# Recommendation model: embedding lookups, pairwise dot products, three dense layers

A Trainium2 kernel in raw Bass, and a series of changes to it. Each change is traced through the code, then its result is given.

The kernel embeds 26 categorical features for 512 samples: sixteen tables are gathered by Pool with indirect DMAs into `e_rows` and transposed by the tensor engine, and ten are looked up as one-hot matmuls against tables split into high and low parts. Per tile of 128 samples the tensor engine forms Gram products, and ACT and the vector engine copy them to `dots`, which are flipped, packed into `band` and transposed back. Three dense layers follow, in two halves of 256 samples. The PSUM buffers `look` and `late` have two banks each and `gram` has two halves of two banks; the lists `LOOK_ORDER` and `LATE_ORDER` number every use of a `look` or `late` bank, and `look_on_act` and `late_on_act` name the engine whose count marks it as emptied. Semaphore counts derived from these lists order the engines.

## The inputs

The reference program's inputs, by name, type and shape:

~~~text
r_dense_features: float32 [512, 128]
ids: int32 [512, 26]
tbl_0: float32 [12500, 128]
tbl_1: float32 [1000, 128]
tbl_2: float32 [1250, 128]
tbl_3: float32 [12500, 128]
tbl_4: float32 [125000, 128]
tbl_5: float32 [1250, 128]
tbl_6: float32 [12500, 128]
tbl_7: float32 [12500, 128]
tbl_8: float32 [1250, 128]
tbl_9: float32 [1000, 128]
tbl_10: float32 [1000, 128]
tbl_11: float32 [1000, 128]
tbl_12: float32 [1250, 128]
tbl_13: float32 [1250, 128]
tbl_14: float32 [1250, 128]
tbl_15: float32 [1000, 128]
tbl_16: float32 [1250, 128]
tbl_17: float32 [12500, 128]
tbl_18: float32 [1250, 128]
tbl_19: float32 [1250, 128]
tbl_20: float32 [1250, 128]
tbl_21: float32 [1000, 128]
tbl_22: float32 [1000, 128]
tbl_23: float32 [1250, 128]
tbl_24: float32 [1250, 128]
tbl_25: float32 [1000, 128]
W_top1: float32 [607, 512]
b_top1: float32 [512]
W_top2: float32 [512, 256]
b_top2: float32 [256]
W_top3: float32 [256, 1]
~~~

## The kernel

This version passes the check below.

~~~python
import concourse.bass as bass
from concourse import mybir
from contextlib import ExitStack
F32 = mybir.dt.float32
F32R = mybir.dt.float32r
I32 = mybir.dt.int32
ACT = mybir.ActivationFunctionType
ALU = mybir.AluOpType
P = 128
B = 512
TILES = B // P
ROWS = [12500, 1000, 1250, 12500, 125000, 1250, 12500, 12500, 1250, 1000, 1000, 1000, 1250,
        1250, 1250, 1000, 1250, 12500, 1250, 1250, 1250, 1000, 1000, 1250, 1250, 1000]
NTAB = len(ROWS)
NF = NTAB + 1
SLOTS = 32
ONE_HOT = [1, 9, 10, 11, 2, 15, 5, 21, 22, 25]
GATHERED = [f for f in range(NTAB) if f not in ONE_HOT]
KP = P
CHUNKS = [-(-ROWS[f] // P) for f in ONE_HOT]
MAXC = max(CHUNKS)
CHUNK0 = [sum(CHUNKS[:i]) for i in range(len(ONE_HOT) + 1)]
NOH, NG = len(ONE_HOT), len(GATHERED)
SLOT_FEATURE = [0] + [f + 1 for f in GATHERED] + [f + 1 for f in ONE_HOT]
GROUP = 4
GROUPS = [list(range(a, min(a + GROUP, NG))) for a in range(0, NG, GROUP)]
NGR = len(GROUPS)
NG_COL = NF
QUADS = P // 32
Q = P // QUADS
CHUNK_Q = 8
NCH = Q // CHUNK_Q
FLAT_W = NF - 1
FLAT = NF * FLAT_W
BAND = 14
BAND_ROWS = NF
NBAND = BAND_ROWS * BAND
KT, KR = 3, 9 * BAND
ONE_AT = NBAND - BAND
assert KT * KR == NBAND and BAND_ROWS * NF - BAND < FLAT + BAND
def band_pair(n):
    if n >= ONE_AT:
        return (NF - 1, n - ONE_AT - 1) if n > ONE_AT else None
    row, e = divmod(n, BAND)
    return divmod(NF * (row + 1) - BAND + e, FLAT_W)
HALVES, HB = 2, B // 2
H1, H2 = 512, 256
N1, N2 = H1 // P, H2 // P
K1 = KT + 1
OH_RING, IDS_RING = 8, 4
WARM_UP = 9
def pair_rows_of_w1():
    rows, seen = [], set()
    for k in range(KT):
        for pair in [band_pair(n) for n in range(k * KR, (k + 1) * KR)] + [None] * (P - KR):
            row = None
            if pair and pair[0] != pair[1]:
                i, j = sorted(SLOT_FEATURE[s] for s in pair)
                if (i, j) not in seen:
                    seen.add((i, j))
                    row = P + i * NF - i * (i + 1) // 2 + (j - i - 1)
            rows.append(row)
    assert len(seen) == NF * (NF - 1) // 2
    return rows
BIAS_ROW = ONE_AT // KR * P + ONE_AT % KR
ACT_CHUNK = [(i, c) for i in range(NOH) for c in ((4, 8) if CHUNKS[i] > 8 else (5,))]
DVE_CHUNK = [(i, c) for i in range(NOH) for c in range(CHUNKS[i]) if (i, c) not in ACT_CHUNK]
def chunks_made(chunks, i):
    return len([k for k in chunks if k[0] <= i])
PIECES = [[(0, 4), (4, CHUNKS[0])]] + [[(0, c)] for c in CHUNKS[1:]]
def pieces_split(i, c=None):
    return sum(len(p) for p in PIECES[:i]) + len([p for p in PIECES[i] if c is None or p[0] <= c])
ALL_GROUPS = [(t, g) for t in range(TILES) for g in range(NGR)]
FIRST_TABLE = 1
EARLY = ALL_GROUPS[:NOH - FIRST_TABLE]
REST = {t: [(t, g) for g in range(NGR) if (t, g) not in EARLY] for t in range(TILES)}
AFTER_TABLES = [g for t in range(TILES) for g in REST[t]]
assert len(AFTER_TABLES) == 7
BESIDE_GRAM = {0: [None, None, AFTER_TABLES[0], None], 1: [None, AFTER_TABLES[1], None, None],
               2: [AFTER_TABLES[3], None, None, AFTER_TABLES[4]], 3: []}
AFTER_DENSE, AFTER_LAYER2, LAST_GROUPS = AFTER_TABLES[2:3], AFTER_TABLES[5:6], AFTER_TABLES[6:]
def looks(ks):
    return [("group", *k) for k in ks if k]
LOOK_ORDER = [("dense",)] + looks(EARLY) + looks(BESIDE_GRAM[0]) + looks(BESIDE_GRAM[1])
LOOK_ORDER += [("turn", 0)] + looks(AFTER_DENSE) + [("turn", 1)] + looks(BESIDE_GRAM[2])
LOOK_ORDER += [("layer2", 0, n) for n in range(N2)] + looks(AFTER_LAYER2) + [("turn", 2)] + looks(LAST_GROUPS)
LOOK_ORDER += [("turn", 3)] + [("layer2", 1, n) for n in range(N2)]
LOOK = {what: n for n, what in enumerate(LOOK_ORDER)}
assert FIRST_TABLE == 1 and all(("group", *k) in LOOK for k in ALL_GROUPS)
def look_on_act(what):
    return what[0] == "layer2" or (what[0] == "group" and what[2] % 2 == 1)
LOOK_ACT = [w for w in LOOK_ORDER if look_on_act(w)]
LOOK_DVE = [w for w in LOOK_ORDER if not look_on_act(w)]
LATE_ORDER = [("table", i) for i in range(NOH)]
for _h in range(HALVES):
    LATE_ORDER += [("layer1", _h, 0), ("layer1", _h, 1), ("layer3", _h)]
LATE = {what: n for n, what in enumerate(LATE_ORDER)}
def late_on_act(what):
    return what[0] == "table"
LATE_ACT = [w for w in LATE_ORDER if late_on_act(w)]
LATE_DVE = [w for w in LATE_ORDER if not late_on_act(w)]
ROWS_OUT = 3 * 32 + NF
def build(nc, dense, ids_rows, ids_bcast, tables, padded, w1, w2, b2, w3, out):
    with ExitStack() as ctx:
        def sb(name, shape, dt=F32):
            return ctx.enter_context(nc.sbuf_tensor(name, shape, dt))
        def sem(name):
            return ctx.enter_context(nc.semaphore(name))
        idx = sb("idx", [P, TILES, NTAB], I32)
        ids = sb("ids", [P, IDS_RING, B], I32)
        row0 = {c: sb(f"row_of_partition_{c}", [P, c]) for c in sorted(set(CHUNKS))}
        x_rows = sb("x_rows", [P, TILES, P])
        e_rows = sb("e_rows", [P, 2, NG, P])
        table = sb("table", [P, 2, MAXC, P])
        table_hi = sb("table_hi", [P, 2, MAXC, P], F32R)
        table_lo = sb("table_lo", [P, 2, MAXC, P], F32R)
        onehot = sb("onehot", [P, OH_RING, B], F32R)
        distance = sb("distance", [P, 2, B])
        eT = sb("eT", [P, B, SLOTS])
        x_hi = sb("x_hi", [P, B], F32R)
        x_lo = sb("x_lo", [P, B], F32R)
        dots = sb("dots", [P, 2, NG_COL, Q])
        flip = sb("flip", [P, NG_COL, Q])
        flat = sb("flat", [P, NF - BAND + NF * (BAND_ROWS - 1)])
        band = sb("band", [P, 2, NBAND])
        pT_hi = sb("pT_hi", [P, KT, HB], F32R)
        pT_lo = sb("pT_lo", [P, KT, HB], F32R)
        w1_raw = sb("w1_raw", [P, K1 + 1, H1])
        w1_hi = sb("w1_hi", [P, K1, H1], F32R)
        w1_lo = table_lo[:, :, :, :].rearrange("p a c d -> p (a c d)")[:, 0:K1 * H1].rearrange(
            "p (k n) -> p k n", n=H1)
        w2_raw = sb("w2_raw", [P, N1, H2])
        w2_hi = sb("w2_hi", [P, N1, H2], F32R)
        w2_lo = onehot[:, 4:6, :].rearrange("p a (k n) -> p (a k) n", n=H2)
        w3_sb = sb("w3_sb", [P, N2])
        b2_sb = sb("b2_sb", [P, N2])
        h1_hi = onehot[:, 0:2, :].rearrange("p a (k b) -> p (a k) b", b=HB)
        h1_lo = onehot[:, 2:4, :].rearrange("p a (k b) -> p (a k) b", b=HB)
        h2 = sb("h2", [P, N2, HB])
        y = sb("y", [1, B])
        ident = sb("ident", [P, P])
        one_col = sb("one_col", [P, P])
        look = ctx.enter_context(nc.psum_tensor("look", [P, 2, B], F32))
        gram = ctx.enter_context(nc.psum_tensor("gram", [P, 2, CHUNK_Q, P], F32))
        late = ctx.enter_context(nc.psum_tensor("late", [P, 2, B], F32))
        idx_in = sem("idx_in")
        ids_in = [sem(f"ids_in{k}") for k in range(IDS_RING)]
        table0_in = [sem(f"table0_in{k}") for k in range(2)]
        table_in = [sem(f"table_in{k}") for k in range(2)]
        x_in = sem("x_in")
        w_in = sem("w_in")
        rows_in = [[sem(f"rows_in{t}_{g}") for g in range(NGR)] for t in range(TILES)]
        y_out = sem("y_out")
        ident_ready = sem("ident_ready")
        row0_ready = sem("row0_ready")
        pads_ready = sem("pads_ready")
        hi_ready = sem("hi_ready")
        lo_ready = sem("lo_ready")
        distance_ready = sem("distance_ready")
        dots_zero = sem("dots_zero")
        flip_ready = sem("flip_ready")
        flat_ready = sem("flat_ready")
        band_ready = sem("band_ready")
        band_one = sem("band_one")
        act_warm = sem("act_warm")
        onehot_act = sem("onehot_act")
        onehot_dve = sem("onehot_dve")
        onehot_used = sem("onehot_used")
        look_full = sem("look_full")
        look_act = sem("look_act")
        look_dve = sem("look_dve")
        x_hi_ready = sem("x_hi_ready")
        w_sum = sem("w_sum")
        w_hi = sem("w_hi")
        w_lo = sem("w_lo")
        gram_full = sem("gram_full")
        dots_act = sem("dots_act")
        dots_dve = sem("dots_dve")
        late_full = sem("late_full")
        late_act = sem("late_act")
        late_dve = sem("late_dve")
        pT_hi_ready = sem("pT_hi_ready")
        h1_hi_ready = sem("h1_hi_ready")
        block = ctx.enter_context(nc.Block())
        def wait_look_done(eng, what):
            if look_on_act(what):
                eng.wait_ge(look_act, LOOK_ACT.index(what) + 1)
            else:
                eng.wait_ge(look_dve, LOOK_DVE.index(what) + 1)
        def wait_look_full(eng, what):
            eng.wait_ge(look_full, LOOK[what] + 1)
        def wait_late_done(eng, what):
            if late_on_act(what):
                eng.wait_ge(late_act, LATE_ACT.index(what) + 1)
            else:
                eng.wait_ge(late_dve, LATE_DVE.index(what) + 1)
        def wait_late_full(eng, what):
            eng.wait_ge(late_full, LATE[what] + 1)
        def wait_onehot_free(eng, free):
            if free < 0:
                return
            k = max(a for a in range(NOH) if CHUNK0[a] <= free)
            if free == CHUNK0[k + 1] - 1:
                wait_late_full(eng, ("table", k))
            else:
                eng.wait_ge(onehot_used, free + 1 - k)
        @block.sync
        def _(sp):
            def load_table(i):
                c = CHUNKS[i]
                if i >= 2:
                    sp.wait_ge(lo_ready, pieces_split(i - 2))
                sp.dma_start(table[0:KP, i % 2, 0:c, :],
                             padded[i].rearrange("(p c) d -> p c d", c=c)).then_inc(table_in[i % 2], 16)
            def load_ids(i):
                if i >= IDS_RING:
                    sp.wait_ge(onehot_dve, chunks_made(DVE_CHUNK, i - IDS_RING))
                    sp.wait_ge(onehot_act, chunks_made(ACT_CHUNK, i - IDS_RING))
                sp.dma_start(ids[:, i % IDS_RING, :], ids_bcast[ONE_HOT[i]:ONE_HOT[i] + 1, :].to_broadcast([P, B])
                             ).then_inc(ids_in[i % IDS_RING], 16)
            load_ids(0)
            for k, (a, c) in enumerate(PIECES[0]):
                sp.dma_start(table[0:KP, 0, a:c, :], padded[0].rearrange(
                    "(p c) d -> p c d", c=CHUNKS[0])[:, a:c, :]).then_inc(table0_in[k], 16)
            load_ids(1)
            load_table(1)
            sp.dma_start(x_rows[:, :, :], dense.rearrange("(t p) d -> p t d", p=P)).then_inc(x_in, 16)
            load_ids(2)
            load_ids(3)
            for i in range(2, NOH):
                load_table(i)
                if i + 2 < NOH:
                    load_ids(i + 2)
                if i == NOH - 1:
                    sp.dma_start(w1_raw[:, :, :], w1).then_inc(w_in, 16)
                    sp.dma_start(w2_raw[:, :, :], w2).then_inc(w_in, 16)
                    sp.dma_start(b2_sb[:, :], b2).then_inc(w_in, 16)
                    sp.dma_start(w3_sb[:, :], w3).then_inc(w_in, 16)
            wait_late_done(sp, ("layer3", HALVES - 1))
            sp.dma_start(out, y[:, :]).then_inc(y_out, 16)
            sp.wait_ge(y_out, 16)
        @block.gpsimd
        def _(pool):
            for c in sorted(row0):
                pool.iota(row0[c][:, :], pattern=[[1, c]], base=0, channel_multiplier=c,
                          allow_small_or_imprecise_dtypes=True).then_inc(row0_ready, 1)
            pool.memset(one_col[:, :], 1.0).then_inc(ident_ready, 1)
            pool.wait_ge(ident_ready, 1)
            pool.affine_select(out=ident[:, :], in_=one_col[:, :], compare_op=ALU.is_equal, fill=0.0,
                               base=0, pattern=[[-1, P]], channel_multiplier=1).then_inc(ident_ready, 1)
            pool.wait_ge(idx_in, 16)
            for t, g in ALL_GROUPS:
                if t >= 2:
                    wait_look_full(pool, ("group", t - 2, g))
                for s in GROUPS[g]:
                    f = GATHERED[s]
                    pool.indirect_dma_start(
                        out=e_rows[:, t % 2, s, :], out_offset=None, in_=tables[f][:, :],
                        in_offset=bass.IndirectOffsetOnAxis(ap=idx[:, t, f:f + 1], axis=0)
                    ).then_inc(rows_in[t][g], 16)
        eT_flat = eT[:, :, :].rearrange("d b s -> d (b s)")
        @block.tensor
        def _(pe):
            def look_bank(what):
                n = LOOK[what]
                if n >= 2:
                    wait_look_done(pe, LOOK_ORDER[n - 2])
                return look[:, n % 2, :]
            def late_bank(what):
                n = LATE[what]
                if n >= 2:
                    wait_late_done(pe, LATE_ORDER[n - 2])
                return late[:, n % 2, :]
            def turn_dense():
                pe.wait_ge(ident_ready, 2)
                pe.wait_ge(x_in, 16)
                bank = look_bank(("dense",))
                for t in range(TILES):
                    last = pe.transpose(bank[:, t * P:(t + 1) * P], x_rows[:, t, :], ident[:, :])
                last.then_inc(look_full, 1)
            def one_hot_product(i):
                bank = late_bank(("table", i))
                for c in range(CHUNKS[i]):
                    if c in [a for a, _ in PIECES[i]]:
                        pe.wait_ge(hi_ready, pieces_split(i, c))
                        pe.wait_ge(lo_ready, pieces_split(i, c))
                    if (i, c) in ACT_CHUNK:
                        pe.wait_ge(onehot_act, ACT_CHUNK.index((i, c)) + 1)
                    else:
                        pe.wait_ge(onehot_dve, DVE_CHUNK.index((i, c)) + 1)
                    hot = onehot[0:KP, (CHUNK0[i] + c) % OH_RING, :]
                    pe.matmul(bank, table_hi[0:KP, i % 2, c, :], hot, start=c == 0, stop=False)
                    last = pe.matmul(bank, table_lo[0:KP, i % 2, c, :], hot, start=False, stop=c == CHUNKS[i] - 1)
                    if c < CHUNKS[i] - 1:
                        last.then_inc(onehot_used, 1)
                last.then_inc(late_full, 1)
            def turn_group(t, g):
                bank = look_bank(("group", t, g))
                pe.wait_ge(rows_in[t][g], 16 * len(GROUPS[g]))
                for k, s in enumerate(GROUPS[g]):
                    last = pe.transpose(bank[:, k * P:(k + 1) * P], e_rows[:, t % 2, s, :], ident[:, :])
                last.then_inc(look_full, 1)
            def gram_tile(t):
                upto = LOOK["group", t, NGR - 1]
                if t == 0:
                    wait_late_done(pe, ("table", NOH - 1))
                    pe.wait_ge(pads_ready, 1)
                pe.wait_ge(look_act, len([w for w in LOOK_ACT if LOOK[w] <= upto]))
                pe.wait_ge(look_dve, len([w for w in LOOK_DVE if LOOK[w] <= upto]))
                for c in range(NCH):
                    n = t * NCH + c
                    if n >= 2:
                        pe.wait_ge(dots_act, n - 1)
                        pe.wait_ge(dots_dve, n - 1)
                    for q in range(CHUNK_Q):
                        b = t * P + (c * CHUNK_Q + q) * QUADS
                        last = pe.matmul(gram[0:ROWS_OUT, n % 2, q, 0:QUADS * NG_COL],
                                         eT_flat[:, b * SLOTS:b * SLOTS + ROWS_OUT],
                                         eT[:, b:b + QUADS, 0:NG_COL], start=True, stop=True)
                    last.then_inc(gram_full, 1)
                    if c < len(BESIDE_GRAM[t]) and BESIDE_GRAM[t][c]:
                        turn_group(*BESIDE_GRAM[t][c])
            def turn_pairs(t):
                bank = look_bank(("turn", t))
                pe.wait_ge(band_ready, 2 * (t + 1))
                for k in range(KT):
                    last = pe.transpose(bank[0:KR, k * P:(k + 1) * P], band[:, t % 2, k * KR:(k + 1) * KR], ident[:, :])
                last.then_inc(look_full, 1)
            def layer1_out(bank, n):
                return bank[:, (n % 2) * HB:(n % 2 + 1) * HB]
            def layer1_dense(h):
                if h == 0:
                    pe.wait_ge(w_hi, K1)
                    pe.wait_ge(w_lo, K1)
                cols = slice(h * HB, (h + 1) * HB)
                for i in range(2):
                    bank = late_bank(("layer1", h, i))
                    for n in (2 * i, 2 * i + 1):
                        o, rows = layer1_out(bank, n), slice(n * P, (n + 1) * P)
                        pe.matmul(o, w1_hi[:, KT, rows], x_hi[:, cols], start=n % 2 == 0, stop=False,
                                  skip_group_check=True)
                        pe.matmul(o, w1_lo[:, KT, rows], x_hi[:, cols], start=False, stop=False,
                                  skip_group_check=True)
                        pe.matmul(o, w1_hi[:, KT, rows], x_lo[:, cols], start=False, stop=False,
                                  skip_group_check=True)
            def layer1_pairs(h):
                def products(i, weights, pairs, last_of_bank):
                    bank = late[:, LATE["layer1", h, i] % 2, :]
                    for n in (2 * i, 2 * i + 1):
                        rows = slice(n * P, (n + 1) * P)
                        for k in range(KT):
                            for w in weights:
                                last = pe.matmul(layer1_out(bank, n), w[0:KR, k, rows], pairs[0:KR, k, :], start=False,
                                                 stop=last_of_bank and k == KT - 1, skip_group_check=True)
                    return last
                for i in range(2):
                    if i == 0:
                        pe.wait_ge(pT_hi_ready, 2 * (h + 1))
                    products(i, (w1_hi, w1_lo), pT_hi, False)
                    if i == 0:
                        wait_look_done(pe, ("turn", 2 * h + 1))
                    products(i, (w1_hi,), pT_lo, True).then_inc(late_full, 1)
            def layer2(h):
                if h == 0:
                    pe.wait_ge(w_hi, K1 + N1)
                    pe.wait_ge(w_lo, K1 + N1)
                banks = [look_bank(("layer2", h, n)) for n in range(N2)]
                def step(n, k):
                    o = banks[n][:, 0:HB]
                    rows = slice(n * P, (n + 1) * P)
                    pe.matmul(o, w2_hi[:, k, rows], h1_hi[:, k, :], start=k == 0, stop=False)
                    pe.matmul(o, w2_hi[:, k, rows], h1_lo[:, k, :], start=False, stop=False)
                    return pe.matmul(o, w2_lo[:, k, rows], h1_hi[:, k, :], start=False, stop=k == N1 - 1)
                wait_late_done(pe, ("layer1", h, 0))
                for n in range(N2):
                    for k in (0, 1):
                        step(n, k)
                wait_late_done(pe, ("layer1", h, 1))
                for n in range(N2):
                    for k in (2, 3):
                        last = step(n, k)
                    last.then_inc(look_full, 1)
            def layer3(h):
                bank = late_bank(("layer3", h))
                for k in range(N2):
                    wait_look_done(pe, ("layer2", h, k))
                    last = pe.matmul(bank[0:1, 0:HB], w3_sb[:, k:k + 1], h2[:, k, :], start=k == 0, stop=k == N2 - 1)
                last.then_inc(late_full, 1)
            def groups(ks):
                for k in ks:
                    turn_group(*k)
            pe.wait_ge(ident_ready, 2)
            for _ in range(WARM_UP):
                pe.matmul(gram[:, 0, 0, :], ident[:, :], ident[:, :], start=True, stop=True)
            for i in range(NOH):
                one_hot_product(i)
                if i >= FIRST_TABLE:
                    turn_group(*EARLY[i - FIRST_TABLE])
                else:
                    turn_dense()
            gram_tile(0)
            gram_tile(1)
            turn_pairs(0)
            layer1_dense(0)
            groups(AFTER_DENSE)
            turn_pairs(1)
            layer1_pairs(0)
            gram_tile(2)
            layer2(0)
            groups(AFTER_LAYER2)
            turn_pairs(2)
            layer3(0)
            layer1_dense(1)
            groups(LAST_GROUPS)
            gram_tile(3)
            turn_pairs(3)
            layer1_pairs(1)
            layer2(1)
            layer3(1)
        def group_copy(eng, copy, t, g, done):
            what = ("group", t, g)
            n = len(GROUPS[g])
            wait_look_full(eng, what)
            s = 1 + GROUPS[g][0]
            copy(eT[:, t * P:(t + 1) * P, s:s + n],
                 look[:, LOOK[what] % 2, 0:n * P].rearrange("d (f b) -> d b f", f=n)).then_inc(done, 1)
        def dots_copy(copy, t, c, j):
            n = t * NCH + c
            rows = slice(32 * j, min(32 * j + 32, ROWS_OUT))
            q0 = c * CHUNK_Q
            return copy(dots[rows, t % 2, :, q0:q0 + CHUNK_Q],
                        gram[rows, n % 2, :, j * NG_COL:(j + 1) * NG_COL].rearrange("f q g -> f g q"))
        def turned(t):
            cols = slice(t % 2 * P, (t % 2 + 1) * P)
            src = look[0:KR, LOOK["turn", t] % 2, 0:KT * P].rearrange("p (k j q) -> p k j q", k=KT, j=QUADS)
            return [src] + [x[0:KR, :, cols].rearrange("p k (q j) -> p k j q", j=QUADS) for x in (pT_hi, pT_lo)]
        def w_piece(k):
            if k < K1:
                return w1_raw[:, k, :], w1_hi[:, k, :], w1_lo[:, k, :]
            return w2_raw[:, k - K1, :], w2_hi[:, k - K1, :], w2_lo[:, k - K1, :]
        @block.scalar
        def _(act):
            def copy(dst, src):
                return act.activation(dst, src, ACT.Copy)
            def split_hi(i):
                if i >= 2:
                    wait_late_full(act, ("table", i - 2))
                for k, (a, c) in enumerate(PIECES[i]):
                    if i == 0:
                        act.wait_ge(table0_in[k], 16)
                    else:
                        act.wait_ge(table_in[i % 2], 16 * (i // 2 + i % 2))
                    copy(table_hi[0:KP, i % 2, a:c, :], table[0:KP, i % 2, a:c, :]).then_inc(hi_ready, 1)
            def one_hot(i, c):
                n = ACT_CHUNK.index((i, c))
                free = CHUNK0[i] + c - OH_RING
                act.activation(distance[0:KP, n % 2, :], ids[0:KP, i % IDS_RING, :], ACT.Abs,
                               bias=row0[CHUNKS[i]][0:KP, c:c + 1], scale=-1.0).then_inc(distance_ready, 1)
                wait_onehot_free(act, free)
                act.wait_ge(distance_ready, n + 1)
                act.activation(onehot[0:KP, (free + OH_RING) % OH_RING, :], distance[0:KP, n % 2, :], ACT.Relu,
                               bias=1.0, scale=-1.0).then_inc(onehot_act, 1)
            def table_copy(i):
                wait_late_full(act, ("table", i))
                copy(eT[:, :, 1 + NG + i], late[:, LATE["table", i] % 2, :]).then_inc(late_act, 1)
            act.dma_start(idx[:, :, :], ids_rows).then_inc(idx_in, 16)
            act.wait_ge(band_one, 1)
            copy(distance[0:1, 0, 0:1], band[0:1, 0, ONE_AT:ONE_AT + 1]).then_inc(act_warm, 1)
            act.wait_ge(row0_ready, len(row0))
            split_hi(0)
            def groups(ks):
                for k in ks:
                    if look_on_act(("group", *k)):
                        group_copy(act, copy, *k, look_act)
            def one_hots(i):
                act.wait_ge(ids_in[i % IDS_RING], 16 * (i // IDS_RING + 1))
                for a, c in ACT_CHUNK:
                    if a == i:
                        one_hot(i, c)
            act.wait_ge(act_warm, 1)
            one_hots(0)
            for i in range(NOH):
                if i + 1 < NOH:
                    split_hi(i + 1)
                if i == 1:
                    wait_look_full(act, ("dense",))
                    bank = look[:, LOOK["dense",] % 2, :]
                    copy(eT[:, :, 0], bank)
                    copy(x_hi[:, :], bank).then_inc(x_hi_ready, 1)
                if i >= 1:
                    table_copy(i - 1)
                if i - 1 >= FIRST_TABLE:
                    groups([EARLY[i - 1 - FIRST_TABLE]])
                if i + 1 < NOH:
                    one_hots(i + 1)
            table_copy(NOH - 1)
            groups(EARLY[-1:])
            act.wait_ge(w_in, 16 * 4)
            act.wait_ge(w_sum, 1)
            def dots_tile(t):
                if t >= 2:
                    act.wait_ge(flip_ready, t - 1)
                for c in range(NCH):
                    act.wait_ge(gram_full, t * NCH + c + 1)
                    dots_copy(copy, t, c, 0)
                    dots_copy(copy, t, c, 1).then_inc(dots_act, 1)
                    groups([k for k in BESIDE_GRAM[t][c:c + 1] if k])
                    if t < 2:
                        raw, hi, _ = w_piece(t * NCH + c)
                        copy(hi, raw).then_inc(w_hi, 1)
            def turn_hi(t):
                if t == 2:
                    wait_late_full(act, ("layer1", 0, 1))
                wait_look_full(act, ("turn", t))
                src, hi, _ = turned(t)
                copy(hi, src).then_inc(pT_hi_ready, 1)
            def h1_split(h):
                if h:
                    wait_look_full(act, ("layer2", h - 1, N2 - 1))
                for i in range(2):
                    wait_late_full(act, ("layer1", h, i))
                    act.activation(h1_hi[:, 2 * i:2 * i + 2, :], late[:, LATE["layer1", h, i] % 2, :].rearrange(
                        "n (k b) -> n k b", k=2), ACT.Relu).then_inc(h1_hi_ready, 1)
            def h2_relu(h):
                if h:
                    wait_late_full(act, ("layer3", h - 1))
                for n in range(N2):
                    wait_look_full(act, ("layer2", h, n))
                    act.activation(h2[:, n, :], look[:, LOOK["layer2", h, n] % 2, 0:HB],
                                   ACT.Relu, bias=b2_sb[:, n:n + 1]).then_inc(look_act, 1)
            dots_tile(0)
            dots_tile(1)
            turn_hi(0)
            groups(AFTER_DENSE)
            turn_hi(1)
            h1_split(0)
            dots_tile(2)
            h2_relu(0)
            groups(AFTER_LAYER2)
            turn_hi(2)
            groups(LAST_GROUPS)
            dots_tile(3)
            turn_hi(3)
            h1_split(1)
            h2_relu(1)
        @block.vector
        def _(dve):
            copy = dve.tensor_copy
            def split_lo(i):
                for a, c in PIECES[i]:
                    dve.wait_ge(hi_ready, pieces_split(i, a))
                    dve.tensor_tensor(table_lo[0:KP, i % 2, a:c, :], table[0:KP, i % 2, a:c, :],
                                      table_hi[0:KP, i % 2, a:c, :].bitcast(F32), ALU.subtract
                                      ).then_inc(lo_ready, 1)
            def one_hot(i, c):
                n = CHUNK0[i] + c
                wait_onehot_free(dve, n - OH_RING)
                dve.tensor_scalar(onehot[0:KP, n % OH_RING, :], ids[0:KP, i % IDS_RING, :],
                                  row0[CHUNKS[i]][0:KP, c:c + 1], None, ALU.is_equal).then_inc(onehot_dve, 1)
            dve.memset(band[:, :, ONE_AT:ONE_AT + 1], 1.0).then_inc(band_one, 1)
            dve.memset(eT[:, :, NF:SLOTS], 0.0).then_inc(pads_ready, 1)
            dve.wait_ge(row0_ready, len(row0))
            def groups(ks):
                for k in ks:
                    if not look_on_act(("group", *k)):
                        group_copy(dve, copy, *k, look_dve)
            def one_hots(i, mine):
                for c in mine:
                    one_hot(i, c)
            mine = [c for a, c in DVE_CHUNK if a == 0]
            dve.wait_ge(ids_in[0], 16)
            one_hots(0, mine[:2])
            split_lo(0)
            one_hots(0, mine[2:])
            for i in range(NOH):
                if i + 1 < NOH:
                    split_lo(i + 1)
                    dve.wait_ge(ids_in[(i + 1) % IDS_RING], 16 * ((i + 1) // IDS_RING + 1))
                    one_hots(i + 1, [c for a, c in DVE_CHUNK if a == i + 1])
                if i == 1:
                    dve.wait_ge(x_hi_ready, 1)
                    dve.tensor_tensor(x_lo[:, :], look[:, LOOK["dense",] % 2, :], x_hi[:, :].bitcast(F32),
                                      ALU.subtract).then_inc(look_dve, 1)
                if i == 2:
                    dve.memset(dots[3 * 32:, :, :, :], 0.0).then_inc(dots_zero, 1)
                if i - 1 >= FIRST_TABLE:
                    groups([EARLY[i - 1 - FIRST_TABLE]])
            dve.wait_ge(w_in, 16 * 4)
            dve.tensor_tensor(w1_raw[:, KT, :], w1_raw[:, KT, :], w1_raw[:, KT + 1, :], ALU.add
                              ).then_inc(w_sum, 1)
            groups(EARLY[-1:])
            def dots_tile(t):
                if t == 0:
                    dve.wait_ge(dots_zero, 1)
                for c in range(NCH):
                    dve.wait_ge(gram_full, t * NCH + c + 1)
                    dots_copy(copy, t, c, 2)
                    dots_copy(copy, t, c, 3).then_inc(dots_dve, 1)
                    groups([k for k in BESIDE_GRAM[t][c:c + 1] if k])
                    if t < 2:
                        raw, hi, lo = w_piece(t * NCH + c)
                        dve.wait_ge(w_hi, t * NCH + c + 1)
                        dve.tensor_tensor(lo, raw, hi.bitcast(F32), ALU.subtract).then_inc(w_lo, 1)
            def flip_tile(t):
                if t >= 2:
                    wait_look_full(dve, ("turn", t - 2))
                dve.wait_ge(dots_act, (t + 1) * NCH)
                dve.wait_ge(dots_dve, (t + 1) * NCH)
                dve.transpose(flip[:, :, :], dots[:, t % 2, :, :]).then_inc(flip_ready, 1)
                dve.wait_ge(flip_ready, t + 1)
                copy(flat[:, 0:FLAT].rearrange("p (g f) -> p g f", f=FLAT_W), flip[:, :, 0:FLAT_W]).then_inc(flat_ready, 1)
                copy(band[:, t % 2, ONE_AT + 1:], flip[:, NF - 1, 0:BAND - 1]).then_inc(band_ready, 1)
                dve.wait_ge(flat_ready, t + 1)
                copy(band[:, t % 2, 0:ONE_AT].rearrange("p (g e) -> p g e", e=BAND),
                     flat[:, NF - BAND:].rearrange("p (g e) -> p g e", e=NF)[:, :, 0:BAND]).then_inc(band_ready, 1)
            def turn_lo(t):
                dve.wait_ge(pT_hi_ready, t + 1)
                src, hi, lo = turned(t)
                dve.tensor_tensor(lo, src, hi.bitcast(F32), ALU.subtract).then_inc(look_dve, 1)
            def h1_rest(h):
                for i in range(2):
                    dve.wait_ge(h1_hi_ready, 2 * h + i + 1)
                    rows = slice(2 * i, 2 * i + 2)
                    dve.scalar_tensor_tensor(out=h1_lo[:, rows, :],
                                             in0=late[:, LATE["layer1", h, i] % 2, :].rearrange(
                                                 "n (k b) -> n k b", k=2),
                                             scalar=0.0, in1=h1_hi[:, rows, :].bitcast(F32),
                                             op0=ALU.max, op1=ALU.subtract).then_inc(late_dve, 1)
            def y_copy(h):
                wait_late_full(dve, ("layer3", h))
                copy(y[0:1, h * HB:(h + 1) * HB], late[0:1, LATE["layer3", h] % 2, 0:HB]).then_inc(late_dve, 1)
            dots_tile(0)
            flip_tile(0)
            dots_tile(1)
            flip_tile(1)
            turn_lo(0)
            groups(AFTER_DENSE)
            turn_lo(1)
            h1_rest(0)
            dots_tile(2)
            flip_tile(2)
            groups(AFTER_LAYER2)
            turn_lo(2)
            y_copy(0)
            groups(LAST_GROUPS)
            dots_tile(3)
            flip_tile(3)
            turn_lo(3)
            h1_rest(1)
            y_copy(1)
def kernel(**inputs):
    import numpy as np
    import concourse.bacc as bacc
    from concourse.bass_utils import run_bass_kernel_spmd
    ids = np.ascontiguousarray(inputs["ids"])
    w1 = np.ascontiguousarray(inputs["W_top1"])
    npairs = NF * (NF - 1) // 2
    w1_rows = np.zeros(((K1 + 1) * P, H1), w1.dtype)
    w1_rows[BIAS_ROW] = inputs["b_top1"]
    for n, r in enumerate(pair_rows_of_w1()):
        if r is not None:
            w1_rows[n] = w1[r]
    w1_rows[KT * P:K1 * P] = w1[0:P]
    w1_rows[K1 * P:] = w1[P + npairs:]
    arrays = {
        "dense": np.ascontiguousarray(inputs["r_dense_features"]),
        "ids_rows": np.ascontiguousarray(ids.reshape(TILES, P, NTAB).transpose(1, 0, 2)),
        "ids_bcast": np.ascontiguousarray(ids.T),
        "w1": np.ascontiguousarray(w1_rows.reshape(K1 + 1, P, H1).transpose(1, 0, 2)),
        "w2": np.ascontiguousarray(np.asarray(inputs["W_top2"]).reshape(N1, P, H2).transpose(1, 0, 2)),
        "b2": np.ascontiguousarray(np.asarray(inputs["b_top2"]).reshape(N2, P).T),
        "w3": np.ascontiguousarray(np.asarray(inputs["W_top3"]).reshape(N2, P).T),
    }
    for f in GATHERED:
        arrays[f"tbl_{f}"] = np.ascontiguousarray(inputs[f"tbl_{f}"])
    for f, c in zip(ONE_HOT, CHUNKS):
        rows = np.asarray(inputs[f"tbl_{f}"])
        arrays[f"tbl_{f}"] = np.zeros((P * c, P), rows.dtype)
        arrays[f"tbl_{f}"][:ROWS[f]] = rows
    nc = bacc.Bacc("TRN2", target_bir_lowering=False, num_devices=1)
    ap = {name: nc.dram_tensor(f"in_{name}", a.shape, mybir.dt.from_np(a.dtype), kind="ExternalInput").ap()
          for name, a in arrays.items()}
    out = nc.dram_tensor("out_y", (1, B), F32, kind="ExternalOutput").ap()
    build(nc, ap["dense"], ap["ids_rows"], ap["ids_bcast"], {f: ap[f"tbl_{f}"] for f in GATHERED},
          [ap[f"tbl_{f}"] for f in ONE_HOT], ap["w1"], ap["w2"], ap["b2"], ap["w3"], out)
    r = run_bass_kernel_spmd(nc, [{f"in_{name}": a for name, a in arrays.items()}], core_ids=[0])
    return r.results[0]["out_y"].reshape(B, 1)
~~~

## The check

Each version is built for the chip and then run in the instruction-level simulator with its race detector on. The run must end, and the outputs must be finite and agree with the reference within bounds. A version can fail by a data race (a PSUM bank conflict among them), a semaphore race, a deadlock, NaN or inf, wrong values, a read of memory that it has not written, or a refusal by the build. The simulator fills memory that was never written with NaN and refuses most reads of bytes that still belong to an earlier tile.

## Change 1, to the kernel above

~~~diff
--- before.py
+++ after.py
@@ -22,7 +22,7 @@
 CHUNK0 = [sum(CHUNKS[:i]) for i in range(len(ONE_HOT) + 1)]
 NOH, NG = len(ONE_HOT), len(GATHERED)
 SLOT_FEATURE = [0] + [f + 1 for f in GATHERED] + [f + 1 for f in ONE_HOT]
-GROUP = 4
+GROUP, GROUPS_AHEAD = 4, 5
 GROUPS = [list(range(a, min(a + GROUP, NG))) for a in range(0, NG, GROUP)]
 NGR = len(GROUPS)
 NG_COL = NF
@@ -110,7 +110,7 @@
         ids = sb("ids", [P, IDS_RING, B], I32)
         row0 = {c: sb(f"row_of_partition_{c}", [P, c]) for c in sorted(set(CHUNKS))}
         x_rows = sb("x_rows", [P, TILES, P])
-        e_rows = sb("e_rows", [P, 2, NG, P])
+        e_rows = sb("e_rows", [P, GROUPS_AHEAD, GROUP, P])
         table = sb("table", [P, 2, MAXC, P])
         table_hi = sb("table_hi", [P, 2, MAXC, P], F32R)
         table_lo = sb("table_lo", [P, 2, MAXC, P], F32R)
@@ -250,12 +250,13 @@
                                base=0, pattern=[[-1, P]], channel_multiplier=1).then_inc(ident_ready, 1)
             pool.wait_ge(idx_in, 16)
             for t, g in ALL_GROUPS:
-                if t >= 2:
-                    wait_look_full(pool, ("group", t - 2, g))
+                n = t * NGR + g
+                if n >= GROUPS_AHEAD:
+                    wait_look_full(pool, ("group", *ALL_GROUPS[n - GROUPS_AHEAD]))
                 for s in GROUPS[g]:
                     f = GATHERED[s]
                     pool.indirect_dma_start(
-                        out=e_rows[:, t % 2, s, :], out_offset=None, in_=tables[f][:, :],
+                        out=e_rows[:, n % GROUPS_AHEAD, s % GROUP, :], out_offset=None, in_=tables[f][:, :],
                         in_offset=bass.IndirectOffsetOnAxis(ap=idx[:, t, f:f + 1], axis=0)
                     ).then_inc(rows_in[t][g], 16)
         eT_flat = eT[:, :, :].rearrange("d b s -> d (b s)")
@@ -298,7 +299,7 @@
                 bank = look_bank(("group", t, g))
                 pe.wait_ge(rows_in[t][g], 16 * len(GROUPS[g]))
                 for k, s in enumerate(GROUPS[g]):
-                    last = pe.transpose(bank[:, k * P:(k + 1) * P], e_rows[:, t % 2, s, :], ident[:, :])
+                    last = pe.transpose(bank[:, k * P:(k + 1) * P], e_rows[:, (t * NGR + g) % GROUPS_AHEAD, k, :], ident[:, :])
                 last.then_inc(look_full, 1)
             def gram_tile(t):
                 upto = LOOK["group", t, NGR - 1]
~~~

This turns `e_rows` from a buffer of two whole tiles into a ring of `GROUPS_AHEAD` slots of `GROUP` features each, and moves Pool's wait to the group five earlier. Two things are to be checked: whether `turn_group` reads exactly the slot and position that the gather wrote, and whether the `look_full` wait covers the last read of the slot being refilled.

`GROUPS` holds four lists of four, and list `g` is `s` = 4g to 4g + 3, so `s % GROUP` equals the position `k` in `enumerate(GROUPS[g])`. Pool writes `e_rows[:, n % GROUPS_AHEAD, s % GROUP, :]` with `n = t * NGR + g`; `turn_group` reads `e_rows[:, (t * NGR + g) % GROUPS_AHEAD, k, :]`. For (1, 2) both give slot 6 % 5 = 1, positions 0 to 3. The read follows `rows_in[t][g]` at 64, the full count of its four gathers, so slot and position match.

Group `n` refills the slot of group `n - 5`, and Pool first waits for that group's `look_full` count. For `n = 15` it is (2, 2), `LOOK` 11, count 12. Only the tensor engine raises `look_full`, and the increment is on the last of four transposes; the Trainium skill's TensorE page has matmuls completing in program order, so the slot's reads are over. Group `n - 5` was gathered earlier in the same Pool loop and is turned before group `n`, so the wait can be met.

Verdict: it passes the check.

Result: the version passed the check.

## Change 2, on top of change 1

~~~diff
--- before.py
+++ after.py
@@ -67,7 +67,7 @@
 DVE_CHUNK = [(i, c) for i in range(NOH) for c in range(CHUNKS[i]) if (i, c) not in ACT_CHUNK]
 def chunks_made(chunks, i):
     return len([k for k in chunks if k[0] <= i])
-PIECES = [[(0, 4), (4, CHUNKS[0])]] + [[(0, c)] for c in CHUNKS[1:]]
+PIECES = [[(0, 2), (2, CHUNKS[0])]] + [[(0, c)] for c in CHUNKS[1:]]
 def pieces_split(i, c=None):
     return sum(len(p) for p in PIECES[:i]) + len([p for p in PIECES[i] if c is None or p[0] <= c])
 ALL_GROUPS = [(t, g) for t in range(TILES) for g in range(NGR)]
@@ -78,17 +78,20 @@
 assert len(AFTER_TABLES) == 7
 BESIDE_GRAM = {0: [None, None, AFTER_TABLES[0], None], 1: [None, AFTER_TABLES[1], None, None],
                2: [AFTER_TABLES[3], None, None, AFTER_TABLES[4]], 3: []}
-AFTER_DENSE, AFTER_LAYER2, LAST_GROUPS = AFTER_TABLES[2:3], AFTER_TABLES[5:6], AFTER_TABLES[6:]
+AFTER_DENSE, LAST_GROUPS = AFTER_TABLES[2:3], AFTER_TABLES[5:]
+TURN2_AFTER = 1
 def looks(ks):
     return [("group", *k) for k in ks if k]
 LOOK_ORDER = [("dense",)] + looks(EARLY) + looks(BESIDE_GRAM[0]) + looks(BESIDE_GRAM[1])
 LOOK_ORDER += [("turn", 0)] + looks(AFTER_DENSE) + [("turn", 1)] + looks(BESIDE_GRAM[2])
-LOOK_ORDER += [("layer2", 0, n) for n in range(N2)] + looks(AFTER_LAYER2) + [("turn", 2)] + looks(LAST_GROUPS)
+LOOK_ORDER += looks(LAST_GROUPS) + [("turn", 2)] + [("layer2", 0, n) for n in range(N2)]
 LOOK_ORDER += [("turn", 3)] + [("layer2", 1, n) for n in range(N2)]
 LOOK = {what: n for n, what in enumerate(LOOK_ORDER)}
 assert FIRST_TABLE == 1 and all(("group", *k) in LOOK for k in ALL_GROUPS)
 def look_on_act(what):
-    return what[0] == "layer2" or (what[0] == "group" and what[2] % 2 == 1)
+    if what[0] == "group":
+        return what[1:] in EARLY or what[2] % 2 == 1
+    return what[0] == "layer2"
 LOOK_ACT = [w for w in LOOK_ORDER if look_on_act(w)]
 LOOK_DVE = [w for w in LOOK_ORDER if not look_on_act(w)]
 LATE_ORDER = [("table", i) for i in range(NOH)]
@@ -96,7 +99,7 @@
     LATE_ORDER += [("layer1", _h, 0), ("layer1", _h, 1), ("layer3", _h)]
 LATE = {what: n for n, what in enumerate(LATE_ORDER)}
 def late_on_act(what):
-    return what[0] == "table"
+    return what[0] == "table" or what == ("layer3", 0)
 LATE_ACT = [w for w in LATE_ORDER if late_on_act(w)]
 LATE_DVE = [w for w in LATE_ORDER if not late_on_act(w)]
 ROWS_OUT = 3 * 32 + NF
@@ -248,6 +251,8 @@
             pool.wait_ge(ident_ready, 1)
             pool.affine_select(out=ident[:, :], in_=one_col[:, :], compare_op=ALU.is_equal, fill=0.0,
                                base=0, pattern=[[-1, P]], channel_multiplier=1).then_inc(ident_ready, 1)
+            pool.wait_ge(ident_ready, 2)
+            pool.memset(dots[3 * 32:, :, :, :], 0.0).then_inc(dots_zero, 1)
             pool.wait_ge(idx_in, 16)
             for t, g in ALL_GROUPS:
                 n = t * NGR + g
@@ -321,6 +326,8 @@
                     last.then_inc(gram_full, 1)
                     if c < len(BESIDE_GRAM[t]) and BESIDE_GRAM[t][c]:
                         turn_group(*BESIDE_GRAM[t][c])
+                    if (t, c) == (3, TURN2_AFTER):
+                        turn_pairs(2)
             def turn_pairs(t):
                 bank = look_bank(("turn", t))
                 pe.wait_ge(band_ready, 2 * (t + 1))
@@ -407,13 +414,11 @@
             turn_pairs(1)
             layer1_pairs(0)
             gram_tile(2)
+            groups(LAST_GROUPS)
+            gram_tile(3)
             layer2(0)
-            groups(AFTER_LAYER2)
-            turn_pairs(2)
             layer3(0)
             layer1_dense(1)
-            groups(LAST_GROUPS)
-            gram_tile(3)
             turn_pairs(3)
             layer1_pairs(1)
             layer2(1)
@@ -506,6 +511,8 @@
                     dots_copy(copy, t, c, 0)
                     dots_copy(copy, t, c, 1).then_inc(dots_act, 1)
                     groups([k for k in BESIDE_GRAM[t][c:c + 1] if k])
+                    if (t, c) == (3, TURN2_AFTER):
+                        turn_hi(2)
                     if t < 2:
                         raw, hi, _ = w_piece(t * NCH + c)
                         copy(hi, raw).then_inc(w_hi, 1)
@@ -536,11 +543,11 @@
             turn_hi(1)
             h1_split(0)
             dots_tile(2)
-            h2_relu(0)
-            groups(AFTER_LAYER2)
-            turn_hi(2)
             groups(LAST_GROUPS)
             dots_tile(3)
+            h2_relu(0)
+            wait_late_full(act, ("layer3", 0))
+            copy(y[0:1, 0:HB], late[0:1, LATE["layer3", 0] % 2, 0:HB]).then_inc(late_act, 1)
             turn_hi(3)
             h1_split(1)
             h2_relu(1)
@@ -582,8 +589,6 @@
                     dve.wait_ge(x_hi_ready, 1)
                     dve.tensor_tensor(x_lo[:, :], look[:, LOOK["dense",] % 2, :], x_hi[:, :].bitcast(F32),
                                       ALU.subtract).then_inc(look_dve, 1)
-                if i == 2:
-                    dve.memset(dots[3 * 32:, :, :, :], 0.0).then_inc(dots_zero, 1)
                 if i - 1 >= FIRST_TABLE:
                     groups([EARLY[i - 1 - FIRST_TABLE]])
             dve.wait_ge(w_in, 16 * 4)
@@ -598,6 +603,8 @@
                     dots_copy(copy, t, c, 2)
                     dots_copy(copy, t, c, 3).then_inc(dots_dve, 1)
                     groups([k for k in BESIDE_GRAM[t][c:c + 1] if k])
+                    if (t, c) == (3, TURN2_AFTER):
+                        turn_lo(2)
                     if t < 2:
                         raw, hi, lo = w_piece(t * NCH + c)
                         dve.wait_ge(w_hi, t * NCH + c + 1)
@@ -640,9 +647,6 @@
             h1_rest(0)
             dots_tile(2)
             flip_tile(2)
-            groups(AFTER_LAYER2)
-            turn_lo(2)
-            y_copy(0)
             groups(LAST_GROUPS)
             dots_tile(3)
             flip_tile(3)
~~~

This reorders the later stages, putting `turn_pairs(2)` inside `gram_tile(3)` and `layer2(0)` after it, gives ACT the early group copies and the first `y` copy, moves the `dots` memset to Pool and shortens the first piece. Two things are to be checked: whether `LOOK_ORDER` and `LATE_ORDER` match the order and engine of every bank's use, and whether `dots_zero` still orders the memset before the `dots` copies.

`LOOK_ORDER` positions 15 to 22 are now groups (3, 0) to (3, 3), turn 2, the two `layer2` banks of half 0 and turn 3. The tensor engine uses them in that order: `gram_tile(2)`, `groups(LAST_GROUPS)`, `turn_pairs(2)` after chunk 1 of `gram_tile(3)`, `layer2(0)`, `turn_pairs(3)`. Both copying engines filter groups through `look_on_act`. `turn_hi(2)` and `turn_lo(2)` also follow chunk 1, and `turn_pairs(2)` needs the bank of (3, 2) and `band_ready >= 6`, both raised by the vector engine before `dots_tile(3)`. ("layer3", 0) is the eleventh entry of `LATE_ACT`; ten `table_copy` calls and ACT's copy into `y` raise `late_act` to 11. The vector engine raises `late_dve` 2 + 2 + 1 = 5 times for five entries. The output DMA's wait for `late_dve >= 5` also covers ACT's half of `y`, because the tensor engine waits for `late_act >= 11` before it fills the bank of ("layer1", 1, 1).

Pool's memset writes `dots` rows 96 to 127 and raises `dots_zero` to 1. Among the copies only `dots_copy(copy, t, c, 3)`, rows 96 to 122, touches them. It runs on the vector engine, which executes `dve.wait_ge(dots_zero, 1)` before its first chunk.

Verdict: it passes the check.

Result: the version passed the check.

## Change 3, to the kernel above

~~~diff
--- before.py
+++ after.py
@@ -546,8 +546,8 @@
         @block.vector
         def _(dve):
             copy = dve.tensor_copy
-            def split_lo(i):
-                for a, c in PIECES[i]:
+            def split_lo(i, pieces):
+                for a, c in pieces:
                     dve.wait_ge(hi_ready, pieces_split(i, a))
                     dve.tensor_tensor(table_lo[0:KP, i % 2, a:c, :], table[0:KP, i % 2, a:c, :],
                                       table_hi[0:KP, i % 2, a:c, :].bitcast(F32), ALU.subtract
@@ -570,11 +570,13 @@
             mine = [c for a, c in DVE_CHUNK if a == 0]
             dve.wait_ge(ids_in[0], 16)
             one_hots(0, mine[:2])
-            split_lo(0)
-            one_hots(0, mine[2:])
+            split_lo(0, PIECES[0][:1])
+            one_hots(0, mine[2:4])
+            split_lo(0, PIECES[0][1:])
+            one_hots(0, mine[4:])
             for i in range(NOH):
                 if i + 1 < NOH:
-                    split_lo(i + 1)
+                    split_lo(i + 1, PIECES[i + 1])
                     dve.wait_ge(ids_in[(i + 1) % IDS_RING], 16 * ((i + 1) // IDS_RING + 1))
                     one_hots(i + 1, [c for a, c in DVE_CHUNK if a == i + 1])
                 if i == 1:
~~~

This gives `split_lo` its pieces as an argument and places two of the first table's one-hot chunks between the splits of its two pieces. Two things are to be checked: whether every piece is split once and in the order that the counts on `hi_ready` and `lo_ready` assume, and whether the one-hots still follow `DVE_CHUNK` order without a circular wait through `onehot_used`.

`PIECES[0]` is (0, 4) and (4, 8). The vector engine now calls `split_lo(0, PIECES[0][:1])` and later `split_lo(0, PIECES[0][1:])`, so each piece is split once and in list order. Inside, `pieces_split(i, a)` asks for `hi_ready >= 1` and then `>= 2`, the order in which ACT's `split_hi(0)` raises it. `lo_ready` becomes 1 and then 2, matching the waits of `one_hot_product` at chunks 0 and 4. Later tables pass `PIECES[i + 1]`, one whole piece each, so the counts run on from 3.

`mine` is 0, 1, 2, 3, 4, 6, 7, with chunk 5 on ACT. The calls take `mine[:2]`, `mine[2:4]` and `mine[4:]`, which is `DVE_CHUNK` order, so `onehot_dve` reaches 4 after chunk 3 and 7 after chunk 7, as the tensor engine counts. The free index `n - OH_RING` runs from -8 to -1, and `wait_onehot_free` returns when `free < 0`. The vector engine therefore waits on no `onehot_used` here; its splits depend on ACT's `split_hi(0)`, which waits on the loads, on Pool's `row0_ready` and on `band_one`, which the vector engine raises at its start.

Verdict: it passes the check.

Result: the version passed the check.

## Change 4, on top of change 1

~~~diff
--- before.py
+++ after.py
@@ -110,7 +110,7 @@
         ids = sb("ids", [P, IDS_RING, B], I32)
         row0 = {c: sb(f"row_of_partition_{c}", [P, c]) for c in sorted(set(CHUNKS))}
         x_rows = sb("x_rows", [P, TILES, P])
-        e_rows = sb("e_rows", [P, GROUPS_AHEAD, GROUP, P])
+        e_rows = sb("e_rows", [P, 2, NG, P])
         table = sb("table", [P, 2, MAXC, P])
         table_hi = sb("table_hi", [P, 2, MAXC, P], F32R)
         table_lo = sb("table_lo", [P, 2, MAXC, P], F32R)
@@ -256,7 +256,7 @@
                 for s in GROUPS[g]:
                     f = GATHERED[s]
                     pool.indirect_dma_start(
-                        out=e_rows[:, n % GROUPS_AHEAD, s % GROUP, :], out_offset=None, in_=tables[f][:, :],
+                        out=e_rows[:, t % 2, s, :], out_offset=None, in_=tables[f][:, :],
                         in_offset=bass.IndirectOffsetOnAxis(ap=idx[:, t, f:f + 1], axis=0)
                     ).then_inc(rows_in[t][g], 16)
         eT_flat = eT[:, :, :].rearrange("d b s -> d (b s)")
@@ -299,7 +299,7 @@
                 bank = look_bank(("group", t, g))
                 pe.wait_ge(rows_in[t][g], 16 * len(GROUPS[g]))
                 for k, s in enumerate(GROUPS[g]):
-                    last = pe.transpose(bank[:, k * P:(k + 1) * P], e_rows[:, (t * NGR + g) % GROUPS_AHEAD, k, :], ident[:, :])
+                    last = pe.transpose(bank[:, k * P:(k + 1) * P], e_rows[:, t % 2, s, :], ident[:, :])
                 last.then_inc(look_full, 1)
             def gram_tile(t):
                 upto = LOOK["group", t, NGR - 1]
~~~

This returns `e_rows` to two whole tiles, indexed by `t % 2` and `s` in both the gathers and `turn_group`, while Pool still waits for the group `GROUPS_AHEAD` earlier. Two things are to be checked: whether that wait covers the last read of the bytes each gather overwrites, and whether it can always be met before the tensor engine needs the gather it holds back.

Gathers write `e_rows[:, t % 2, s, :]` and `turn_group` reads the same index. The bytes of (t, g) were last used by (t - 2, g), eight groups earlier. Pool waits for the group five earlier: for (2, 0), `n = 8`, it is (0, 3), `LOOK` 4, so `look_full >= 5`, while the overwritten (0, 0) brought the count to 2. Groups stand in `LOOK_ORDER` in `ALL_GROUPS` order, only the tensor engine raises `look_full`, and its matmuls complete in program order. The higher count covers the older read; groups 0 to 7 write bytes not used before.

Pool gathers in group order, so group `n - 5` is issued before Pool waits for its turn. Ahead of that turn the tensor engine depends on gathers only through earlier turns and through `gram_tile(t)`, which waits for copies up to `LOOK["group", t, NGR - 1]`. (2, 3) is turned before `gram_tile(2)` and (3, 3) before `gram_tile(3)`. The chain descends to groups 0 to 4, which Pool gathers without a `look_full` wait, so each wait is met.

Verdict: it passes the check.

Result: the version passed the check.

## Change 5, on top of change 2

~~~diff
--- before.py
+++ after.py
@@ -89,9 +89,7 @@
 LOOK = {what: n for n, what in enumerate(LOOK_ORDER)}
 assert FIRST_TABLE == 1 and all(("group", *k) in LOOK for k in ALL_GROUPS)
 def look_on_act(what):
-    if what[0] == "group":
-        return what[1:] in EARLY or what[2] % 2 == 1
-    return what[0] == "layer2"
+    return what[0] == "layer2" or (what[0] == "group" and what[2] % 2 == 1)
 LOOK_ACT = [w for w in LOOK_ORDER if look_on_act(w)]
 LOOK_DVE = [w for w in LOOK_ORDER if not look_on_act(w)]
 LATE_ORDER = [("table", i) for i in range(NOH)]
@@ -99,7 +97,7 @@
     LATE_ORDER += [("layer1", _h, 0), ("layer1", _h, 1), ("layer3", _h)]
 LATE = {what: n for n, what in enumerate(LATE_ORDER)}
 def late_on_act(what):
-    return what[0] == "table" or what == ("layer3", 0)
+    return what[0] == "table"
 LATE_ACT = [w for w in LATE_ORDER if late_on_act(w)]
 LATE_DVE = [w for w in LATE_ORDER if not late_on_act(w)]
 ROWS_OUT = 3 * 32 + NF
@@ -554,8 +552,8 @@
         @block.vector
         def _(dve):
             copy = dve.tensor_copy
-            def split_lo(i):
-                for a, c in PIECES[i]:
+            def split_lo(i, pieces):
+                for a, c in pieces:
                     dve.wait_ge(hi_ready, pieces_split(i, a))
                     dve.tensor_tensor(table_lo[0:KP, i % 2, a:c, :], table[0:KP, i % 2, a:c, :],
                                       table_hi[0:KP, i % 2, a:c, :].bitcast(F32), ALU.subtract
@@ -578,11 +576,13 @@
             mine = [c for a, c in DVE_CHUNK if a == 0]
             dve.wait_ge(ids_in[0], 16)
             one_hots(0, mine[:2])
-            split_lo(0)
-            one_hots(0, mine[2:])
+            split_lo(0, PIECES[0][:1])
+            one_hots(0, mine[2:4])
+            split_lo(0, PIECES[0][1:])
+            one_hots(0, mine[4:])
             for i in range(NOH):
                 if i + 1 < NOH:
-                    split_lo(i + 1)
+                    split_lo(i + 1, PIECES[i + 1])
                     dve.wait_ge(ids_in[(i + 1) % IDS_RING], 16 * ((i + 1) // IDS_RING + 1))
                     one_hots(i + 1, [c for a, c in DVE_CHUNK if a == i + 1])
                 if i == 1:
~~~

This restores the earlier `look_on_act` and `late_on_act`, and interleaves the first table's `split_lo` pieces with its one-hot chunks. Two things are to be checked: whether the splits and one-hots of the first table keep the order that `lo_ready` and `onehot_dve` counts assume, and whether the engine that copies `("layer3", 0)` into `y` raises the semaphore on which `wait_late_done` waits.

`PIECES[0]` is (0, 2) and (2, 8), and `DVE_CHUNK` gives the first table chunks 0, 1, 2, 3, 4, 6, 7. The vector engine makes two, splits piece one, makes two, splits piece two and makes three, so `lo_ready` and `onehot_dve` rise in the counted order. `n - OH_RING` is negative throughout, so `wait_onehot_free` returns. This place holds.

`late_on_act` now names only tables, so ("layer3", 0) is third in `LATE_DVE` and `wait_late_done` asks for `late_dve >= 3`. The copy into `y[0:1, 0:HB]` runs on ACT and raises `late_act`; `h1_rest(0)` leaves `late_dve` at 2. In `layer1_dense(1)`, `late_bank(("layer1", 1, 1))` is position 14 and waits for position 12, ("layer3", 0).

The next `late_dve` increment is in `h1_rest(1)`, behind `turn_lo(3)`. That needs `pT_hi_ready >= 4` from ACT's `turn_hi(3)`, which needs `look_full >= 23` from `turn_pairs(3)`, which the tensor engine issues after `layer1_dense(1)`. The circle closes with 2 against 3.

Verdict: it deadlocks.

Result: the version deadlocked.

~~~text
DeadlockException: Deadlock detected!
simulate(): machine quiescent with 22 timeline(s) still parked — deadlock:
  core 0 I-1280: parked on SemWait { wait: SyncWait { sync_type: semaphore, id: 143, ant_name: Some("look_full"), wait_mode: sem_ge_imm, wait_value: Some(23), wait_reg: None }, receive_overhead_ns: 8 }
  core 0 I-1282: parked on DeviceAcquire { device: Engine { engine: Activation, component: WAIT_STAGE }, role: OTHER, parts: DeviceParts { mask: 65535, mode: 0 } }
  core 0 I-1595: parked on SemWait { wait: SyncWait { sync_type: semaphore, id: 156, ant_name: Some("pT_hi_ready"), wait_mode: sem_ge_imm, wait_value: Some(4), wait_reg: None }, receive_overhead_ns: 7 }
  core 0 I-1597: parked on DeviceAcquire { device: Engine { engine: DVE, component: WAIT_STAGE }, role: OTHER, parts: DeviceParts { mask: 65535, mode: 0 } }
[cut]
~~~
